# Graph network with neighbour averaging, gated recurrence, masked attention and normalisation

A Trainium2 kernel in raw Bass, and a series of changes to it. Each change is traced through the code, then its result is given.

The kernel runs a neighbour-averaging layer, five gated recurrent steps and two masked attention layers over 2048 nodes of width 256. Each engine has its own program in one block, and only semaphores order them. Adjacency row blocks are cast into the four slots of `a16`, transposed on the tensor engine through PSUM banks 6 and 7, and stored in `At8`, from which the vector engine makes the masks for `aggregate`. In the first attention layer a pipeline of slots transposes probability blocks into banks 4 and 5; the scalar and vector engines copy them to `PT` as `TAKER` says, and `products` consumes them a quarter at a time. `s_T`, `s_PT` and `s_pv` count the transposes, copies and products.

## The inputs

The reference program's inputs, by name, type and shape:

~~~text
x: float32 [2048, 256]
adj: int32 [2048, 2048]
L0_gnn_W_self: float32 [256, 256]
L0_gnn_b_self: float32 [256]
L0_gnn_W_nb: float32 [256, 256]
L0_gnn_b_nb: float32 [256]
L0_gnn_W_comb: float32 [512, 256]
L0_gnn_b_comb: float32 [256]
L1_gnn_in_W: float32 [256, 256]
L1_gnn_in_b: float32 [256]
L1_gnn_out_W: float32 [256, 256]
L1_gnn_out_b: float32 [256]
L1_gnn_r_W: float32 [256, 768]
L1_gnn_r_b: float32 [256]
L1_gnn_z_W: float32 [256, 768]
L1_gnn_z_b: float32 [256]
L1_gnn_h_W: float32 [256, 768]
L1_gnn_h_b: float32 [256]
L1_gnn_o1_W: float32 [256, 256]
L1_gnn_o1_b: float32 [256]
L1_gnn_o2_W: float32 [256, 256]
L1_gnn_o2_b: float32 [256]
L2_gnn_x2: float32 [2048, 256]
L2_gnn_v: float32 [2048, 256]
L3_gnn_W1: float32 [128, 256]
L3_gnn_w2: float32 [128]
L3_gnn_b2: float32 [1]
L3_gnn_w3: float32 [128]
L3_gnn_b3: float32 [1]
~~~

## The kernel

This version passes the check below. Parts that the changes do not touch are left out, as marked.

~~~python
from contextlib import ExitStack
import concourse.bass as bass
from concourse import mybir
P = 128
F32 = mybir.dt.float32
F32R = mybir.dt.float32r
BF16 = mybir.dt.bfloat16
F16 = mybir.dt.float16
I32 = mybir.dt.int32
F8 = mybir.dt.float8e4
ALU = mybir.AluOpType
ACT = mybir.ActivationFunctionType
AX = mybir.AxisListType
N = 2048
D = 256
T = N // P
FT = D // P
CH = 512
C = N // CH
TC = CH // P
STEPS = 5
HEADS = 8
HD = D // HEADS
EPS = 1e-5
NEG_INIT = -3.4e38
FINISH = 2
RING = 4
def program(nc, a, out):
    ctx = ExitStack()
    with ctx:
        def sem(name):
            return ctx.enter_context(nc.semaphore(name))
        def sb(name, shape, dt, scope=ctx):
            return scope.enter_context(nc.sbuf_tensor(name, shape, dt))
        x1_dram = nc.dram_tensor("x1_rows_scratch", [N, D], F32, kind="Internal").ap()
        ps = ctx.enter_context(nc.psum_tensor("ps", [P, 8, 512], F32))
        identf = sb("identf", [P, P], F32)
        identh = sb("identh", [P, P], F16)
        onesf = sb("onesf", [P, P], F32)
        onesh = sb("onesh", [P, P], F16)
        eps_col = sb("eps_col", [P, 1], F32)
        stats = sb("stats", [P, TC, 6], F32)
        TURN = [6, 7, 1, 2, 3, 6, 7, 4]
        mv = sb("mv", [P, T, 2], F32)
        rstd = sb("rstd", [P, T], F32)
        graph = ExitStack()
        A8 = sb("A8", [P, T, N], F8, graph)
        At8 = sb("At8", [P, T, N], F8, graph)
        xT = sb("xT", [P, FT, N], F32, graph)
# ... lines 50 to 64 left out
        TT = sb("TT", [P, FT, CH], F32, fin)
# ... lines 66 to 68 left out
        SX = sb("SX", [P, 2, FT, CH], F32R, graph)
        RX = sb("RX", [P, 2, FT, CH], F32R, graph)
        l0 = ExitStack()
        stage = sb("stage", [P, 2, N], I32, l0)
        a16 = sb("a16", [P, TC, N], F16, l0)
        xb = sb("xb", [P, T, 3, D], BF16, l0)
        mk = sb("mk", [P, RING, CH], F16, l0)
# ... lines 76 to 99 left out
        RT = sb("RT", [P, 2 * FT, gates], F32, prep)
        prep.close()
        U = sb("U", [P, 2, 2 * FT, CH], F32R, l1)
# ... lines 103 to 106 left out
        PT = sb("PT", [P, 2, 4, CH], F32, l2)
# ... lines 108 to 155 left out
        s_bstat = sem("s_bstat")
        s_cast = sem("s_cast")
        s_cast8 = sem("s_cast8")
        s_tadj = sem("s_tadj")
        s_tadj_out = sem("s_tadj_out")
        s_w0t = sem("s_w0t")
# ... lines 162 to 193 left out
        s_dwp = sem("s_dwp")
        s_dwp_out = sem("s_dwp_out")
        s_state = sem("s_state")
        s_turn = sem("s_turn")
        s_hi = sem("s_hi")
        s_rows = sem("s_rows")
        s_prod = sem("s_prod")
        s_U = sem("s_U")
        s_gate = sem("s_gate")
        s_r = sem("s_r")
        s_z = sem("s_z")
        s_rs = sem("s_rs")
        s_h = sem("s_h")
        s_upd = sem("s_upd")
        s_ow = sem("s_ow")
        s_ot = sem("s_ot")
        s_ot_out = sem("s_ot_out")
        s_x1r = [sem(f"s_x1r{b}") for b in range(2)]
        s_o1 = sem("s_o1")
        s_o1_out = sem("s_o1_out")
        s_o2 = sem("s_o2")
        s_y1 = sem("s_y1")
        s_var1 = sem("s_var1")
        s_std1 = sem("s_std1")
        s_x2 = sem("s_x2")
        s_kin = [sem(f"s_kin{b}") for b in range(2)]
        s_v = sem("s_v")
        s_passed = {"dve": sem("s_passed_dve"), "pool": sem("s_passed_pool")}
        s_fin2 = sem("s_fin2")
        s_stat2 = sem("s_stat2")
        s_f3 = sem("s_f3")
        s_khi = sem("s_khi")
        s_klo = sem("s_klo")
        s_kt = sem("s_kt")
        s_kout = [sem(f"s_kout{b}") for b in range(2)]
        s_adj2 = sem("s_adj2")
        s_bias2 = sem("s_bias2")
        s_qhi = sem("s_qhi")
        s_qlo = sem("s_qlo")
        s_qT = sem("s_qT")
        s_qout = [sem(f"s_qout{b}") for b in range(2)]
        s_score = sem("s_score")
        s_masked = sem("s_masked")
        s_neg = sem("s_neg")
        s_exp = sem("s_exp")
        s_T = sem("s_T")
        s_PT = {"act": sem("s_PT_act"), "dve": sem("s_PT_dve")}
        s_pv = sem("s_pv")
        s_o = sem("s_o")
        s_oT = sem("s_oT")
        s_att = sem("s_att")
        s_var2 = sem("s_var2")
        s_std2 = sem("s_std2")
        s_x3 = sem("s_x3")
        s_w3 = sem("s_w3")
        s_u = sem("s_u")
        s_u_out = sem("s_u_out")
        s_x3t = sem("s_x3t")
        s_x3t_out = sem("s_x3t_out")
        s_f = sem("s_f")
        s_f_out = sem("s_f_out")
        s_adj3 = [sem(f"s_adj3{b}") for b in range(2)]
        s_bias3 = sem("s_bias3")
        s_logit = sem("s_logit")
        s_l3 = sem("s_l3")
        s_neg3 = sem("s_neg3")
        s_exp3 = sem("s_exp3")
        s_T3 = sem("s_T3")
        s_T3_out = sem("s_T3_out")
        s_val = sem("s_val")
        s_val_out = sem("s_val_out")
        s_var3 = sem("s_var3")
        s_std3 = sem("s_std3")
        s_y3 = sem("s_y3")
        s_out = sem("s_out")
        s_dve = sem("s_dve")
        s_act = sem("s_act")
        x_rows = a["x"].rearrange("(t p) d -> p t d", p=P)
        adj_rows = a["adj"].rearrange("(t p) n -> t p n", p=P)
        x1_rows = x1_dram.rearrange("(t p) d -> p t d", p=P)
        W0_BITS = 6
        GROUPS = 2 * T
        TAKER = ["dve" if b % 4 == 3 or (b % 4 == 2 and (b // 4) % 2) else "act" for b in range(T)]
        TAKEN = {who: TAKER.count(who) for who in ("act", "dve")}
        def wait_block_taken(eng, g, b):
            who = TAKER[b]
            eng.wait_ge(s_PT[who], TAKEN[who] * g + TAKER[:b + 1].count(who))
        def take_block(eng, copy, g, b, has_before):
            eng.wait_ge(s_T, T * g + b + 1)
            q = b // 4
            if has_before or q >= 2:
                eng.wait_ge(s_pv, 4 * g + q - 1)
            copy(PT[:, q % 2, b % 4, :], ps[:, 4 + b % 2, :]).then_inc(s_PT[TAKER[b]], 1)
        def layer2(eng, slot):
            for gamma in range(4):
                for j in range(4):
                    slot(gamma // 2, gamma, gamma, j, gamma >= 1, gamma >= 2, True, True)
            with eng.Fori(1, T // 2 - 1) as i:
                for gamma in range(4):
                    for j in range(4):
                        slot(2 * i + gamma // 2, 4 * i + gamma, gamma, j, True, True, True, True)
            for gamma in range(4):
                for j in range(4):
                    slot(T - 2 + gamma // 2, GROUPS - 4 + gamma, gamma, j, True, True, True, gamma < 2)
            for j in range(4):
                slot(T, GROUPS, 0, j, True, True, False, False)
            for j in range(3):
                slot(T, GROUPS + 1, 1, j, False, True, False, False)
        block = ctx.enter_context(nc.Block())
        @block.gpsimd
        def _(pool):
            pool.memset(identf[:, :], 0.0).then_inc(s_const, 1)
            pool.memset(identh[:, :], 0.0).then_inc(s_const, 1)
            pool.memset(onesf[:, :], 1.0).then_inc(s_const, 1)
            pool.memset(onesh[:, :], 1.0).then_inc(s_const, 1)
            pool.memset(eps_col[:, :], EPS).then_inc(s_const, 1)
            pool.wait_ge(s_const, 5)
            for m in (identf, identh):
                pool.affine_select(out=m[:, :], in_=m[:, :], compare_op=ALU.not_equal, fill=1.0, base=0,
                                   pattern=[[-1, P]], channel_multiplier=1).then_inc(s_const, 1)
            for c in range(C):
                if c >= 1:
                    pool.wait_ge(s_lin_out, TC * c)
                pool.dma_start(xres[:, :, :], x_rows[:, c * TC:(c + 1) * TC, :]).then_inc(s_xres, 16)
                pool.wait_ge(s_x1, TC * (c + 1))
                pool.dma_start(x1_rows[:, c * TC:(c + 1) * TC, :], y0[:, :, :]).then_inc(s_x1_saved, 16)
            pool.wait_ge(s_x1_saved, 16 * C)
            pool.wait_ge(s_state, 4 + C * STEPS)
            for c in range(C):
                if c >= 2:
                    pool.wait_ge(s_y1, TC * (c - 1) + 1)
                pool.dma_start(x1r[:, c % 2, :, :], x1_rows[:, c * TC:(c + 1) * TC, :]).then_inc(s_x1r[c % 2], 16)
            pool.wait_ge(s_prod, 16 * STEPS)
            def bias_2(t, b, used):
                pool.wait_ge(s_adj2, 16 * t + 16)
                if used:
                    pool.wait_ge(s_neg, 8 * t - 8)
                pool.sem_inc(s_passed["pool"], 1)
                pool.tensor_scalar(bias2[:, b, :], adj2[:, :], 0.0, -9e15, ALU.is_le, ALU.mult).then_inc(s_bias2, 1)
            bias_2(0, 0, False)
            bias_2(1, 1, False)
            with pool.Fori(1, T // 2) as i:
                for b in range(2):
                    bias_2(2 * i + b, b, True)
            def bias_3(t, k, b, used):
                pool.wait_ge(s_adj3[b], 16 * k + 16)
                if used:
                    pool.wait_ge(s_neg3, t - 1)
                pool.sem_inc(s_passed["pool"], 1)
                pool.tensor_scalar(bias3[:, b, :], adj3[:, b, :], 0.0, -1e9, ALU.is_le, ALU.mult).then_inc(s_bias3, 1)
            bias_3(0, 0, 0, False)
            bias_3(1, 0, 1, False)
            with pool.Fori(1, T // 2) as i:
                for b in range(2):
                    bias_3(2 * i + b, i, b, True)
        @block.sync
        def _(sp):
# ... lines 351 to 357 left out
            for t in range(T):
                if t >= 2:
                    sp.wait_ge(s_cast, t - 1)
                sp.dma_start(stage[:, t % 2, :], adj_rows[t]).then_inc(s_adj[t % 2], 16)
            sp.wait_ge(s_xb, 1)
            sp.wait_ge(s_xt, 2 * C)
# ... lines 364 to 384 left out
            def load_adj2(t, used):
                if used:
                    sp.wait_ge(s_bias2, t)
                sp.dma_start(adj2[:, :], adj_rows[t]).then_inc(s_adj2, 16)
            load_adj2(0, False)
            for t in range(T):
                if t >= 2:
# ... lines 392 to 414 left out
        def _(act):
            def copy(dst, src, **kw):
                return act.activation(dst, src, ACT.Copy, **kw)
# ... lines 418 to 430 left out
            def tadj_out(t):
                for h in range(2):
                    act.wait_ge(s_tadj, 2 * t + h + 1)
                    copy(At8[:, 8 * h:8 * h + 8, t * P:(t + 1) * P],
                         ps[:, 6 + h, :].bitcast(F16).rearrange("p (b n) -> p b n", n=P),
                         saturate=False).then_inc(s_tadj_out, 1)
            def x1t_out(c):
                for f in range(FT):
                    act.wait_ge(s_x1t, FT * c + f + 1)
                    copy(xT[:, f, c * CH:(c + 1) * CH], ps[:, 4 + f, :]).then_inc(s_x1t_out, 1)
# ... lines 441 to 453 left out
            for n in range(9):
                g, kk = n // 3, n % 3
                act.wait_ge(s_gt, n + 1)
                dst = (RT[:, 2 * kk:2 * kk + 2, g * D:(g + 1) * D] if kk < 2 else Wg[:, 0, 4:6, g * D:(g + 1) * D])
                copy(dst, ps[:, 4 + n % 2, :].rearrange("p (k n) -> p k n", k=2)).then_inc(s_gt_out, 1)
            for n in range(4):
# ... lines 460 to 462 left out
            with act.Fori(0, STEPS) as i:
# ... lines 464 to 468 left out
                for c in range(C):
# ... lines 470 to 474 left out
                    for j in range(2 * FT):
                        act.wait_ge(s_gate, 24 * i + 6 * c + j + 1)
                        act.activation(gz[:, j, :], ps[:, 4 + j, :], ACT.Sigmoid, bias=gb[:, j:j + 1])\
                            .then_inc(s_r if j < 2 else s_z, 1)
                        if j == 1:
                            act.wait_ge(s_rs, 8 * i + 2 * c + 1)
# ... lines 481 to 507 left out
            SCALE = float(HD) ** -0.5
            def q_hi(t):
                for r in (0, 1):
                    act.activation(qstk[:, :, r, :], xr[:, t, :].rearrange("p (h d) -> p h d", h=HEADS), ACT.Copy,
                                   scale=SCALE).then_inc(s_qhi, 1)
            def q_out(t, b):
                act.wait_ge(s_qT, 2 * t + 1)
                copy(qst[:, b, 0:4, :], ps[:, 7, :].rearrange("p (h n) -> p h n", h=4)).then_inc(s_qout[0], 1)
# ... lines 516 to 518 left out
            def slot(t, g, gamma, j, has1, has2, front, more):
                hh, n = gamma % 2, 4 * g + j
                ring = 4 * gamma + j
                if has2 and j == 1:
                    act.wait_ge(s_pv, 4 * g - 4)
                    copy(oT2[:, :], ps[:, 6, 0:P]).then_inc(s_o, 1)
                if more and hh == 1 and j == 0:
                    q_hi(t + 1)
                if more and hh == 1 and j == 3:
                    q_out(t + 1, (gamma // 2 + 1) % 2)
                if has1:
                    for b in range(4 * j, 4 * j + 4):
                        if TAKER[b] == "act":
                            take_block(act, copy, g - 1, b, has2)
                if front:
# ... lines 534 to 551 left out
            def tile3(t, b, first):
                act.wait_ge(s_neg3, t + 1)
                act.activation(coef[:, b, :], coef[:, b, :], ACT.Exp, bias=neg3[:, b:b + 1],
                               accum_out=rsum3[:, b:b + 1]).then_inc(s_exp3, 1)
                for c in range(C):
                    act.wait_ge(s_T3, C * t + c + 1)
                    copy(coefT[:, b, c * CH:(c + 1) * CH], ps[:, 2 + c, :]).then_inc(s_T3_out, 1)
            with act.Fori(0, T // 2) as i:
                for b in range(2):
                    tile3(2 * i + b, b, False)
            act.wait_ge(s_var3, 1)
            act.activation(rstd[:, :], mv[:, :, 1], ACT.Sqrt, bias=eps_col[:, 0:1]).then_inc(s_std3, 1)
        @block.tensor
        def _(pe):
# ... lines 566 to 576 left out
                    for j in range(2):
                        mm = pe.matmul(ps[:, k, i * D:(i + 1) * D], w_tr[:, 2 * k + j, i * P:(i + 1) * P],
                                       w_raw[:, 4 + 2 * k + j, :], start=(j == 0), stop=(j == 1))
                mm.then_inc(s_w0c, 1)
            pe.wait_ge(s_bstat, 1)
            for j in range(4):
                pe.matmul(ps[:, 2, 0:D], bstat[:, j, :], w_raw[:, 4 + j, :], start=(j == 0), stop=False)
            pe.matmul(ps[:, 2, 0:D], onesf[0:1, :], bcomb[:, :], start=False, stop=True).then_inc(s_w0c, 1)
            pe.wait_ge(s_x, 16)
            for n in range(2 * C):
                f, c = n // C, n % C
                if n < 2:
                    pe.wait_ge(s_w0t_out, n + 1)
                else:
                    pe.wait_ge(s_xt_out, n - 1)
                for q in range(TC):
                    mm = pe.transpose(ps[:, 4 + n % 2, q * P:(q + 1) * P],
                                      x32[:, c * TC + q, f * P:(f + 1) * P], identf[:, :])
                mm.then_inc(s_xt, 1)
            def transpose_adj(t):
                pe.wait_ge(s_cast, t + 1)
                for h in range(2):
                    if t >= 1:
                        pe.wait_ge(s_tadj_out, 2 * t - 1 + h)
                    bank = ps[:, 6 + h, :].bitcast(F16)
                    for b in range(8):
                        m = 8 * h + b
                        mm = pe.transpose(bank[:, b * P:(b + 1) * P], a16[:, t % TC, m * P:(m + 1) * P], identh[:, :])
                    mm.then_inc(s_tadj, 1)
            def aggregate(c):
                if c == 0:
                    pe.wait_ge(s_xb, 1)
                    pe.wait_ge(s_w0c_out, 3)
                else:
                    pe.wait_ge(s_agg_out, c)
                for m in range(T):
                    pe.wait_ge(s_mask, c * T + m + 1)
                    mask = mk[:, m % RING, :]
                    for f in range(FT):
                        for s in range(3):
                            pe.matmul(ps[:, f, :], xb[:, m, s, f * P:(f + 1) * P], mask,
                                      start=(m == 0 and s == 0), stop=(m == T - 1 and s == 2))
                    if m == 0 and c >= 1:
                        pe.wait_ge(s_lin_out, TC * c - 1)
                    pe.matmul(ps[:, 2, :], onesh[:, :], mask, start=(m == 0), stop=(m == T - 1)).then_inc(s_agg_m, 1)
            def linear(c):
                pe.wait_ge(s_agg_out, c + 1)
                if c == 0:
                    pe.wait_ge(s_xt_out, 2 * C)
                for q in range(TC):
                    n = c * TC + q
                    if n >= 2:
                        pe.wait_ge(s_lin_out, n - 1)
                    o = ps[:, 2 + q % 2, 0:D]
                    for f in range(FT):
                        pe.matmul(o, xT[:, f, n * P:(n + 1) * P], W0[:, f, :], start=(f == 0), stop=False)
                    for f in range(FT):
                        mm = pe.matmul(o, aggT[:, f, q * P:(q + 1) * P], W0[:, FT + f, :], start=False,
                                       stop=(f == FT - 1))
                    mm.then_inc(s_lin, 1)
            def transpose_x1(c):
                pe.wait_ge(s_x1, TC * (c + 1))
                for f in range(FT):
                    if c >= 1:
                        pe.wait_ge(s_x1t_out, FT * (c - 1) + f + 1)
                    for q in range(TC):
                        mm = pe.transpose(ps[:, 4 + f, q * P:(q + 1) * P], y0[:, q, f * P:(f + 1) * P], identf[:, :])
                    mm.then_inc(s_x1t, 1)
# ... lines 645 to 657 left out
            for m in range(T):
                for c in range(C):
                    pe.matmul(ps[32 * c:32 * c + 8, 0, :], sel[:, 0, :], At8[:, m, c * CH:(c + 1) * CH],
                              start=(m == 0), stop=False, tile_position=(0, 32 * c))
            for m in range(T):
                for c in range(C):
                    mm = pe.matmul(ps[32 * c:32 * c + 8, 0, :], sel[:, 1, :], A8[:, m, c * CH:(c + 1) * CH],
                                   start=False, stop=(m == T - 1), tile_position=(0, 32 * c))
            mm.then_inc(s_deg, 1)
            pe.wait_ge(s_x1t_out, FT * C)
# ... lines 668 to 683 left out
            for n in range(4):
                io, i = n // 2, n % 2
                if n >= 2:
                    pe.wait_ge(s_wlo, n - 1)
                for lo, hi, bank in ((0, 512, 0), (512, gates, 1)):
                    for j in range(2):
                        mm = pe.matmul(ps[:, 2 * (n % 2) + bank, 0:hi - lo], ioW[:, 2 * io + j, i * P:(i + 1) * P],
                                       RT[:, 2 * io + j, lo:hi], start=(j == 0), stop=(j == 1))
                mm.then_inc(s_wg, 1)
            pe.wait_ge(s_sel, 2)
            for lo, hi, bank in ((0, 512, 6), (512, gates, 7)):
                for j in range(4):
                    mm = pe.matmul(ps[0:8, bank, 0:hi - lo], bst1[:, j, :], RT[:, j, lo:hi], start=(j == 0), stop=(j == 3))
            mm.then_inc(s_dwp, 1)
            pe.wait_ge(s_wlo, 4)
            pe.wait_ge(s_dwp_out, 1)
            pe.wait_ge(s_drows, 1)
            def turn(i, p):
                pe.wait_ge(s_state, 4 * i + p // 2 + 1)
                if p in (5, 6):
                    pe.wait_ge(s_rows, 8 * i + p - 4)
                for t in range(2):
                    for f in range(FT):
                        n = 2 * p + t
                        mm = pe.transpose(ps[:, TURN[p], t * D + f * P:t * D + (f + 1) * P],
                                          xT[:, f, n * P:(n + 1) * P], identf[:, :])
                mm.then_inc(s_turn, 1)
            with pe.Fori(0, STEPS) as i:
                pe.wait_ge(s_z, 8 * i + 8)
                for p in range(4):
                    turn(i, p)
                for c in range(C):
                    moving = [At8, At8, A8, A8]
                    for g in range(2 * FT):
                        f = g % 2
                        if c == 0 and g == 1:
                            pe.wait_ge(s_rows, 8 * i + 8)
                        if c >= 1:
                            pe.wait_ge(s_Ulo, 16 * i + 4 * (c - 1) + g + 1)
                        for m in range(T):
                            if c == 0 and g == 0 and m % 2 == 0:
                                if m >= 2 and m // 2 + 3 < 8:
                                    turn(i, m // 2 + 3)
                                pe.wait_ge(s_rows, 8 * i + m // 2 + 1)
                            for s in range(2):
                                mm = pe.matmul(ps[:, g, :], rows16[:, m, s, f * P:(f + 1) * P],
                                               moving[g][:, m, c * CH:(c + 1) * CH], start=(m == 0 and s == 0),
                                               stop=(m == T - 1 and s == 1))
                        mm.then_inc(s_prod, 1)
                    cols = slice(c * CH, (c + 1) * CH)
                    def gate(j):
                        o, w = ps[:, 4 + j % 4, :], slice(j * P, (j + 1) * P)
                        pe.matmul(o, dw[:, w], drows[:, cols], start=True, stop=False)
                        def three(k, src, f, last=False):
                            for wp, xp in ((0, 0), (0, 1), (1, 0)):
                                mm = pe.matmul(o, Wg[:, wp, k, w], src[:, xp, f, :], start=False,
                                               stop=(last and wp == 1))
                            return mm
                        if j == 0:
                            pe.wait_ge(s_slo, 4 * i + c + 1)
                        if j < 4:
                            for f in range(FT):
                                three(4 + f, SX, f)
                        for g in range(2 * FT):
                            if j == 0:
                                pe.wait_ge(s_Ulo, 16 * i + 4 * c + g + 1)
                            mm = three(g, U, g, j < 4 and g == 3)
                        if j >= 4:
                            pe.wait_ge(s_rs, 8 * i + 2 * c + 2)
                            for f in range(FT):
                                mm = three(4 + f, RX, f, f == 1)
                        mm.then_inc(s_gate, 1)
# ... lines 756 to 800 left out
            def turn_q(t, hh):
                if hh == 0:
                    pe.wait_ge(s_qlo, 2 * t + 2)
                else:
                    pe.wait_ge(s_qout[0], t + 1)
                for h in range(4):
                    mm = pe.transpose(ps[:, 7, h * P:(h + 1) * P],
                                      qstk[:, 4 * hh + h, :, :].bitcast(F32).rearrange("p a b -> p (a b)"),
                                      identf[:, :])
                mm.then_inc(s_qT, 1)
# ... lines 811 to 815 left out
            def products(g, q):
                hh = q[1]
                for who in ("act", "dve"):
                    wait_block_taken(pe, g, max(b for b in range(4 * q[0] + 4) if TAKER[b] == who))
                for b in range(4 * q[0], 4 * q[0] + 4):
                    for h in range(4):
                        col = (4 * hh + h) * HD
                        mm = pe.matmul(ps[h * HD:(h + 1) * HD, 6, 0:P], v_sb[:, b, col:col + HD],
                                       PT[:, q[0] % 2, b % 4, h * P:(h + 1) * P], start=(b == 0), stop=(b == T - 1),
                                       tile_position=(0, h * HD))
                mm.then_inc(s_pv, 1)
            def scores(t, g, gamma, j, u, first):
                h = 4 * (gamma % 2) + j
                if j == 0 and u == 0:
                    pe.wait_ge(s_qout[gamma % 2], t + 1)
                if not first:
                    pe.wait_ge(s_masked, 2 * (4 * g + j) + u - 1)
                for w in range(2):
                    mm = pe.matmul(ps[:, 2 * u + w, :], qst[:, gamma // 2, h, :],
                                   kst[:, h, (2 * u + w) * CH:(2 * u + w + 1) * CH], start=True, stop=True)
                mm.then_inc(s_score, 1)
            def slot(t, g, gamma, j, has1, has2, front, more):
                hh = gamma % 2
                if j < 3:
                    ahead = (t, g, gamma, j + 1)
                else:
                    ahead = (t + hh, g + 1, (gamma + 1) % 4, 0)
                is_ahead = front and (more or gamma < 3 or j < 3)
                if has1 and j == 0:
                    pe.wait_ge(s_exp, 4 * g)
                for b in range(4 * j, 4 * j + 4):
                    if b % 4 == 2 and is_ahead:
                        scores(*ahead, 0, False)
                    if has1:
                        if b >= 2:
# ... lines 851 to 856 left out
                        mm.then_inc(s_T, 1)
                if has2 and j == 1:
                    pe.wait_ge(s_o, g - 1)
                    pe.transpose(ps[:, 7, 0:P], oT2[:, :], identf[:, :]).then_inc(s_oT, 1)
# ... lines 861 to 865 left out
                if is_ahead:
                    scores(*ahead, 1, False)
                if more and hh == 1 and j >= 2:
                    if j == 2:
                        if has2:
# ... lines 871 to 903 left out
            def tile3(t, b, first, used):
# ... lines 905 to 921 left out
                mm.then_inc(s_val, 1)
            tile3(0, 0, True, False)
            tile3(1, 1, False, False)
            with pe.Fori(1, T // 2) as i:
                for b in range(2):
                    tile3(2 * i + b, b, False, True)
        @block.vector
        def _(dve):
            steps = [0]
            def link(ins):
                steps[0] += 1
                ins.then_inc(s_dve, 1)
                dve.wait_ge(s_dve, steps[0])
            dve.wait_ge(s_x, 16)
            r = rest[:, :, :]
            link(dve.tensor_copy(xb[:, :, 0, :], x32[:, :, :]))
            link(dve.tensor_tensor(r, x32[:, :, :], xb[:, :, 0, :], ALU.subtract))
            link(dve.tensor_copy(xb[:, :, 1, :], r))
            link(dve.tensor_tensor(r, r, xb[:, :, 1, :], ALU.subtract))
            dve.tensor_copy(xb[:, :, 2, :], r).then_inc(s_xb, 1)
            dve.wait_ge(s_const, 7)
            dve.wait_ge(s_w0, 16 * W0_BITS)
            for j in range(4):
                last = dve.tensor_scalar(bstat[:, j, :], onesf[:, :], bcol0[:, j:j + 1], None, ALU.mult)
            last.then_inc(s_bstat, 1)
            def cast(t):
                dve.wait_ge(s_adj[t % 2], 16 * (t // 2 + 1))
                if t >= TC:
                    dve.wait_ge(s_tadj, 2 * (t - TC + 1))
                    dve.wait_ge(s_cast8, t - TC + 1)
                dve.tensor_copy(a16[:, t % TC, :], stage[:, t % 2, :]).then_inc(s_cast, 1)
                dve.wait_ge(s_cast, t + 1)
                dve.tensor_copy(A8[:, t, :], a16[:, t % TC, :], saturate=False).then_inc(s_cast8, 1)
            def mask(c, m):
                n = c * T + m
                if m == 0:
                    dve.wait_ge(s_tadj_out, 2 * TC * (c + 1))
                if n >= RING:
                    dve.wait_ge(s_agg_m, n - RING + 1)
                dve.tensor_scalar(mk[:, m % RING, :], At8[:, m, c * CH:(c + 1) * CH], 0.0, None, ALU.is_gt).then_inc(s_mask, 1)
            def mean_of_neighbours(c):
                dve.wait_ge(s_agg_m, T * (c + 1))
                if c >= 1:
                    dve.wait_ge(s_lin, TC * c)
                link(dve.tensor_scalar(rdeg[:, :], ps[:, 2, :], 1.0, None, ALU.max))
                link(dve.reciprocal(rdeg[:, :], rdeg[:, :]))
                for f in range(FT):
                    last = dve.tensor_tensor(aggT[:, f, :], ps[:, f, :], rdeg[:, :], ALU.mult)
                last.then_inc(s_agg_out, 1)
            def residual(c):
                dve.wait_ge(s_xres, 16 * (c + 1))
                if c == 0:
                    dve.wait_ge(s_w0c_out, 3)
                else:
                    dve.wait_ge(s_x1_saved, 16 * c)
                    dve.wait_ge(s_x1t, FT * c)
                for q in range(TC):
                    n = c * TC + q
                    dve.wait_ge(s_lin, n + 1)
                    link(dve.tensor_tensor(y0[:, q, :], ps[:, 2 + q % 2, 0:D], bias0[:, :], ALU.add))
# ... lines 982 to 988 left out
                    if q == TC - 1:
                        ins.then_inc(s_var0, 1)
                    else:
                        link(ins)
            def normalise(c):
                dve.wait_ge(s_std0, c + 1)
                r = rstd[:, c * TC:(c + 1) * TC]
                link(dve.reciprocal(r, r))
                for q in range(TC):
                    n = c * TC + q
                    dve.tensor_scalar(y0[:, q, :], y0[:, q, :], mv[:, n, 0:1], rstd[:, n:n + 1], ALU.subtract,
                                      ALU.mult).then_inc(s_x1, 1)
# ... lines 1001 to 1004 left out
            for c in range(C):
                for m in range(RING, T):
                    mask(c, m)
                    if m % 3 == 0 and m >= 6 and c + 1 < C:
                        cast(TC * (c + 1) + m // 3 - 2)
                mean_of_neighbours(c)
# ... lines 1011 to 1034 left out
            def split_rows(dst, src, masks):
                link(dve.tensor_copy(dst, src))
                link(dve.tensor_tensor(src, src, dst.bitcast(F32), ALU.subtract))
                link(dve.tensor_scalar(src, src, dmask[:, masks + 1:masks + 2], None, ALU.mult))
                return dve.scalar_tensor_tensor(dst, dst.bitcast(F32), dmask[:, masks:masks + 1], src, ALU.mult, ALU.add)
            for n in range(9):
                g, kk = n // 3, n % 3
                if kk == 2:
                    dve.wait_ge(s_gt_out, n + 1)
                    w = slice(g * D, (g + 1) * D)
                    link(dve.tensor_tensor(Wg[:, 1, 4:6, w], ps[:, 4 + n % 2, :].rearrange("p (k n) -> p k n", k=2),
                                           Wg[:, 0, 4:6, w].bitcast(F32), ALU.subtract))
                    dve.sem_inc(s_gt_lo, 1)
            for n in range(4):
                dve.wait_ge(s_wg_out, n + 1)
# ... lines 1050 to 1058 left out
            dve.memset(rstd[:, :], 0.0).then_inc(s_drows, 1)
            dve.sem_inc(s_z, 8)
            dve.sem_inc(s_state, 4)
            with dve.Fori(0, STEPS) as i:
                for p in range(T // 2):
# ... lines 1064 to 1088 left out
            for c in range(C):
                dve.wait_ge(s_x1r[c % 2], 16 * (c // 2 + 1))
                for q in range(TC):
# ... lines 1092 to 1098 left out
                    if n == T - 1:
                        ins.then_inc(s_var1, 1)
                    else:
                        link(ins)
            dve.wait_ge(s_std1, 1)
# ... lines 1104 to 1116 left out
            SCALE = float(HD) ** -0.5
            def q_lo(t):
                for r in (0, 1):
                    dve.wait_ge(s_qhi, 2 * t + r + 1)
                    dve.scalar_tensor_tensor(qstk[:, :, 2 + r, :], xr[:, t, :].rearrange("p (h d) -> p h d", h=HEADS),
                                             SCALE, qstk[:, :, r, :].bitcast(F32), ALU.mult, ALU.subtract)\
                        .then_inc(s_qlo, 1)
            def q_out(t, b):
                dve.wait_ge(s_qT, 2 * t + 2)
                dve.tensor_copy(qst[:, b, 4:8, :], ps[:, 7, :].rearrange("p (h n) -> p h n", h=4)).then_inc(s_qout[1], 1)
            q_lo(0)
            q_out(0, 0)
            def slot(t, g, gamma, j, has1, has2, front, more):
                hh, n = gamma % 2, 4 * g + j
                ring = 4 * gamma + j
                if has2 and j == 2:
                    old = (gamma + 2) % 4
                    rows = xr[:, t - 1, hh * P:(hh + 1) * P]
# ... lines 1135 to 1144 left out
                    if hh == 1:
                        dve.wait_ge(s_fin2, base + 2)
                        dve.sem_inc(s_passed["dve"], 1)
                        dve.bn_stats(stats[:, 0, :], row2[:, :]).then_inc(s_stat2, 1)
                        dve.tensor_copy(xr[:, t - 1, :], row2[:, :]).then_inc(s_stat2, 1)
                        dve.wait_ge(s_stat2, 4 * t - 2)
                        dve.sem_inc(s_passed["dve"], 1)
                        dve.bn_aggr(mv1[:, :], stats[:, 0, :]).then_inc(s_stat2, 1)
                        dve.wait_ge(s_stat2, 4 * t - 1)
                        dve.tensor_copy(mv[:, t - 1, :], mv1[:, :]).then_inc(s_stat2, 1)
                if front:
                    if hh == 0 and j == 0:
                        dve.wait_ge(s_bias2, t + 1)
                    if has2:
                        dve.wait_ge(s_T, T * (g - 1))
                    for u in range(2):
                        half = slice(u * 1024, (u + 1) * 1024)
                        dve.wait_ge(s_score, 2 * n + u + 1)
                        dve.sem_inc(s_passed["dve"], 1)
                        dve.tensor_tensor_reduce(prob[:, 4 * hh + j, half],
                                                 ps[:, 2 * u:2 * u + 2, :].rearrange("p a b -> p (a b)"),
# ... lines 1166 to 1168 left out
                    dve.tensor_scalar(neg2[:, ring:ring + 1], mx2[:, ring, 0:1], mx2[:, ring, 1:2], -1.0, ALU.max,
                                      ALU.mult).then_inc(s_neg, 1)
                if more and hh == 1 and j == 1:
                    q_lo(t + 1)
                if has1:
# ... lines 1174 to 1243 left out
NAMES = ["x", "adj", "L0_gnn_W_self", "L0_gnn_b_self", "L0_gnn_W_nb", "L0_gnn_b_nb", "L0_gnn_W_comb", "L0_gnn_b_comb",
# ... lines 1245 to 1247 left out
def kernel(**inputs):
# ... lines 1249 to 1254 left out
    for name in NAMES:
        v = _np.ascontiguousarray(inputs[name])
        arrays[f"in_{name}_dram"] = v
        args[name] = nc.dram_tensor(f"in_{name}_dram", v.shape, _mybir.dt.from_np(v.dtype), kind="ExternalInput").ap()
    out = nc.dram_tensor("out_0_dram", (N, D), F32, kind="ExternalOutput").ap()
# ... lines 1260 to 1263 left out
~~~

## The check

Each version is built for the chip and then run in the instruction-level simulator with its race detector on. The run must end, and the outputs must be finite and agree with the reference within bounds. A version can fail by a data race (a PSUM bank conflict among them), a semaphore race, a deadlock, NaN or inf, wrong values, a read of memory that it has not written, or a refusal by the build. The simulator fills memory that was never written with NaN and refuses most reads of bytes that still belong to an earlier tile.

## Change 1, to the kernel above

This one passes the check and is taken as given; a later change starts from it.

~~~diff
--- before.py
+++ after.py
@@ -218,7 +218,7 @@
         s_x2 = sem("s_x2")
         s_kin = [sem(f"s_kin{b}") for b in range(2)]
         s_v = sem("s_v")
-        s_passed = {"dve": sem("s_passed_dve"), "pool": sem("s_passed_pool")}
+        s_passed = {"dve": sem("s_passed_dve"), "pool": sem("s_passed_pool"), "pe": sem("s_passed_pe")}
         s_fin2 = sem("s_fin2")
         s_stat2 = sem("s_stat2")
         s_f3 = sem("s_f3")
@@ -273,7 +273,7 @@
         x1_rows = x1_dram.rearrange("(t p) d -> p t d", p=P)
         W0_BITS = 6
         GROUPS = 2 * T
-        TAKER = ["dve" if b % 4 == 3 or (b % 4 == 2 and (b // 4) % 2) else "act" for b in range(T)]
+        TAKER = ["dve" if b % 4 == 3 else "act" for b in range(T)]
         TAKEN = {who: TAKER.count(who) for who in ("act", "dve")}
         def wait_block_taken(eng, g, b):
             who = TAKER[b]
@@ -718,13 +718,16 @@
                         f = g % 2
                         if c == 0 and g == 1:
                             pe.wait_ge(s_rows, 8 * i + 8)
+                            pe.sem_inc(s_passed["pe"], 1)
                         if c >= 1:
                             pe.wait_ge(s_Ulo, 16 * i + 4 * (c - 1) + g + 1)
+                            pe.sem_inc(s_passed["pe"], 1)
                         for m in range(T):
                             if c == 0 and g == 0 and m % 2 == 0:
                                 if m >= 2 and m // 2 + 3 < 8:
                                     turn(i, m // 2 + 3)
                                 pe.wait_ge(s_rows, 8 * i + m // 2 + 1)
+                                pe.sem_inc(s_passed["pe"], 1)
                             for s in range(2):
                                 mm = pe.matmul(ps[:, g, :], rows16[:, m, s, f * P:(f + 1) * P],
                                                moving[g][:, m, c * CH:(c + 1) * CH], start=(m == 0 and s == 0),
~~~

## Change 2, to the kernel above

~~~diff
--- before.py
+++ after.py
@@ -273,7 +273,7 @@
         x1_rows = x1_dram.rearrange("(t p) d -> p t d", p=P)
         W0_BITS = 6
         GROUPS = 2 * T
-        TAKER = ["dve" if b % 4 == 3 or (b % 4 == 2 and (b // 4) % 2) else "act" for b in range(T)]
+        TAKER = ["dve" if b % 4 == 3 else "act" for b in range(T)]
         TAKEN = {who: TAKER.count(who) for who in ("act", "dve")}
         def wait_block_taken(eng, g, b):
             who = TAKER[b]
~~~

The change gives blocks 6 and 14 of each group to "act" instead of "dve" in `TAKER`, leaving "dve" with every fourth block. Two things are to be checked: whether the `s_PT` thresholds in `wait_block_taken` and `products` follow the new split for every block, and whether the copies into `PT` and the transposes into banks 4 and 5 can always proceed in the new order without a circular wait.

With "dve" only at `b % 4 == 3`, `TAKEN` becomes 12 and 4. `take_block` raises `s_PT[TAKER[b]]` by one, and `wait_block_taken` counts the same list: block 6 is 12g + 6, block 14 is 12g + 12. For quarter q, `products` picks blocks 4q + 2 and 4q + 3, awaiting 12g + 3q + 3 and 4g + q + 1. The thresholds follow the split.

In slot j = 1 of group g the scalar engine copies blocks 4, 5 and 6 of group g − 1. All three share one `s_pv` count, so block 6 adds only `s_T` at 16(g − 1) + 7. Before transposing it, the tensor engine's `scores(*ahead, 0, False)` awaits `s_masked` at 8g + 3. That is half 0 of the vector engine's slot, under `if front:` and ahead of its `if has1:`, fed by scores issued in slot j = 0. Banks 4 and 5 are emptied for blocks 6 and 7 by blocks 4 and 5, earlier in the scalar queue. For block 14 the mask count is 8g + 7, and `q_out(t + 1)` stands ahead of the copies. Each wait points to earlier work, so no circle closes.

Verdict: it passes the check.

Result: the version passed the check.

## Change 3, to the kernel above

~~~diff
--- before.py
+++ after.py
@@ -601,7 +601,7 @@
                     bank = ps[:, 6 + h, :].bitcast(F16)
                     for b in range(8):
                         m = 8 * h + b
-                        mm = pe.transpose(bank[:, b * P:(b + 1) * P], a16[:, t % TC, m * P:(m + 1) * P], identh[:, :])
+                        mm = pe.transpose(bank[:, b * P:(b + 1) * P], a16[:, t % 2, m * P:(m + 1) * P], identh[:, :])
                     mm.then_inc(s_tadj, 1)
             def aggregate(c):
                 if c == 0:
~~~

The change makes `transpose_adj` index `a16` by `t % 2` instead of `t % TC`, leaving `cast` as it is. Two things are to be checked: whether the `a16` slot that `transpose_adj(t)` reads is the one `cast(t)` filled for every `t`, and whether the `s_tadj` wait in `cast` covers the last transpose that reads the slot about to be overwritten.

`cast(t)` fills `a16[:, t % TC, :]` with `TC` = 4, while `transpose_adj(t)` awaits `s_cast` at t + 1 and then reads slot `t % 2`. For t = 0 and 1 the slots agree. For t = 2 the cast wrote slot 2, but the transpose reads slot 0, which still holds row block 0; t = 3 reads block 1 from slot 1. At t = 4 and 5 the slots agree again, and t = 6 and 7 read blocks 4 and 5.

`cast(4)` awaits `s_tadj` at 2, which covers `transpose_adj(0)` but not `transpose_adj(2)`, whose end makes 6. Yet `cast(4)` stands behind `mask(0, 6)`, and chunk 0's mask at `m == 0` awaits `s_tadj_out` at 8, which needs `s_tadj` at 8. Transposes 0 to 3 are over, so no read meets the overwrite.

The fault is a fixed wrong index. `tadj_out` stores block t at `t * P:(t + 1) * P` of `At8`, so blocks 2, 3, 6, 7, 10, 11, 14 and 15 hold the rows of nodes 256 lower. `mask` and `moving` read them: half the nodes use another node's neighbours, and finite but wrong values reach the output.

Verdict: it gives wrong values.

Result: the version gave wrong values.

~~~text
output 0 (2048, 256): relative error 4.306e-02 (under 2e-2 is asked for); farthest at (1901, 49): -0.2962489128112793 for 0.10291765630245209
~~~

## Change 4, on top of change 1

~~~diff
--- before.py
+++ after.py
@@ -273,7 +273,7 @@
         x1_rows = x1_dram.rearrange("(t p) d -> p t d", p=P)
         W0_BITS = 6
         GROUPS = 2 * T
-        TAKER = ["dve" if b % 4 == 3 else "act" for b in range(T)]
+        TAKER = ["dve" if b % 4 == 3 or (b % 4 == 2 and (b // 4) % 2) else "act" for b in range(T)]
         TAKEN = {who: TAKER.count(who) for who in ("act", "dve")}
         def wait_block_taken(eng, g, b):
             who = TAKER[b]
~~~

The change restores the `TAKER` rule that gives "dve" blocks 6 and 14 as well as every fourth block, keeping the `s_passed["pe"]` increments. Two things are to be checked: whether the `s_PT` counts in `wait_block_taken` and `products` agree with the copies each engine issues, and whether each `PT` slot and each of banks 4 and 5 is reused only after its last reader.

The restored rule gives "dve" blocks 3, 6, 7, 11, 14 and 15, so `TAKEN` is 10 and 6. `take_block` raises `s_PT[TAKER[b]]` from the list that `wait_block_taken` counts. For q = 0 to 3, `products` picks "act" blocks 2, 5, 10 and 13, giving 10g + 3, 5, 8 and 10, and "dve" blocks 3, 7, 11 and 15, giving 6g + 1, 3, 4 and 6. The Trainium skill's page "TensorE: Matmul & The Clock Gate" calls both engines' queues strict FIFO, so each count covers the whole quarter.

`take_block` writes `PT[:, q % 2, b % 4, :]` after `s_pv` reaches 4g + q − 1. `products` adds one a quarter, so that count ends quarter q − 2, or quarter q + 2 of group g − 1 when q < 2: the last reader of the slot. The first group's quarters 0 and 1 have no earlier reader.

Block 8 follows block 6 in bank 4, and block 9 follows block 7 in bank 5. The last reader is the copy, whose own increment is what `wait_block_taken` names: 6g + 2 for block 6, 6g + 3 for block 7. Reuse follows the read.

Verdict: it passes the check.

Result: the version passed the check.
